# A change to a kernel

A Trainium2 kernel in raw Bass. Each change is traced through the code before it is run; then its result is given, and at the end why.

## The inputs

From the reference program:

~~~python
kernel_name = 'mk_recurrent_d2_jaxref_r8_4ca49e'
~~~

The reference program's inputs, by name, type and shape:

~~~text
L0_attn_x: float32 [2, 1024, 256]
L0_attn_W_Q: float32 [256, 256]
L0_attn_W_K: float32 [128, 256]
L0_attn_W_V: float32 [128, 256]
L0_attn_W_O: float32 [256, 256]
L0_ffn_lut: float32 [16]
L0_ffn_gate_idx: int32 [688, 256]
L0_ffn_up_idx: int32 [688, 256]
L0_ffn_down_idx: int32 [256, 688]
L1_attn_Wx: float32 [256, 256]
L1_attn_Ww: float32 [256, 256]
L1_attn_bw: float32 [256]
L1_attn_Wk: float32 [256, 256]
L1_attn_Wv: float32 [256, 256]
L1_attn_Wr: float32 [256, 256]
L1_attn_Wout: float32 [256, 256]
L1_attn_gamma: float32 [256]
L1_attn_beta: float32 [256]
L1_ffn_gate_w: float32 [8, 256]
L1_ffn_expert_gate: float32 [8, 176, 256]
L1_ffn_expert_up: float32 [8, 176, 256]
L1_ffn_expert_down: float32 [8, 256, 176]
L1_ffn_shared_gate: float32 [352, 256]
L1_ffn_shared_up: float32 [352, 256]
L1_ffn_shared_down: float32 [256, 352]
~~~

## The kernel

This version passes the check below. Parts that the changes do not touch are left out, as marked.

~~~python
from contextlib import ExitStack
import concourse.bass as bass
from concourse import mybir
F32 = mybir.dt.float32
F32R = mybir.dt.float32r
BF16 = mybir.dt.bfloat16
I32 = mybir.dt.int32
U32 = mybir.dt.uint32
ALU = mybir.AluOpType
ACT = mybir.ActivationFunctionType
AX_X = mybir.AxisListType.X
AX_XY = mybir.AxisListType.XY
P = 128
B, S, E = 2, 1024, 256
# ... lines 15 to 17 left out
BLK = 512
NB = T // BLK
TPB = BLK // P
HEADS, G, HD = 16, 2, 16
KV = HEADS // G
HALF = HD // 2
NPART = 2
HI, LO = range(NPART)
Q_SLOTS = (HI, HI, LO)
K_SLOTS = (LO, HI, HI)
NROW = len(Q_SLOTS) * HD
NAUG = NROW + NPART
HEAD_ROWS = 64
NQK = 4
VW = 32
INTER = 688
LUT = 16
# ... lines 35 to 58 left out
        def at(name, shape, dt, offset):
            return nc.alloc_sbuf_tensor_at(name, shape, dt, offset=offset)
# ... lines 61 to 67 left out
        m.at, m.sem = at, sem
# ... lines 69 to 99 left out
def qkv_stage(nc, m, a):
    at, sem, bank = m.at, m.sem, m.bank
# ... lines 102 to 104 left out
    m.p0 = b
# ... lines 106 to 122 left out
    assert b <= nc.sbuf_usable_end, b
# ... lines 124 to 132 left out
    prod_q, prod_k, rot_ready, part_hi, part_lo = (
        local(n) for n in ("prod_q", "prod_k", "rot_ready", "part_hi", "part_lo"))
    kd_ready, kd_hi, kd_lo = local("kd_ready"), local("kd_hi"), local("kd_lo")
    m.kd_out = kd_out = local("kd_out")
    ones_ready = m.ones_ready = sem("ones_ready")
    part_out = m.part_out = [sem("part_out0"), sem("part_out1")]
    m.qk_in = [sem(f"qk_in{i}") for i in range(NQK)]
# ... lines 140 to 142 left out
    m.qk_at = nc.sbuf_usable_end // 32 * 32 - 2 * NQK * S * 4
    m.QS = [at(f"QS{i}", [P, S], F32R, m.qk_at + i * S * 4) for i in range(NQK)]
    m.KS = [at(f"KS{i}", [P, S], F32R, m.qk_at + (NQK + i) * S * 4) for i in range(NQK)]
    part_at = m.part_at = m.qk_at - 2 * 3 * NPART * BLK * 4
    assert b <= part_at, b
    part = at("part", [P, 2, 3, NPART, BLK], F32R, part_at)
    krot = [at("k_rotated0", [P, BLK], F32, m.rot_at + 2 * BLK * 4), at("k_rotated1", [P, BLK], F32, m.p0)]
    kd = at("k_diff", [P, BLK], F32, m.p0 + BLK * 4)
    kdl = at("k_diff_l", [P, BLK], F32R, m.p0 + BLK * 4)
    kdh = at("k_diff_h", [P, BLK], F32R, m.qkv_end)
    assert 2 * BLK * 4 <= KC * NQ * 4
    LOADS = m.LOADS = 2 * G
    def load_qk(queue, n, heads=range(G)):
        bb, kv = divmod(n, KV)
        q = n % NQK
        if n >= NQK:
            queue.wait_ge(m.s_ps, (n - NQK + 1) * (S // P) * (G * S // BLK))
        seq = slice(bb * S, (bb + 1) * S)
        for g in heads:
            rows = slice(g * HEAD_ROWS, g * HEAD_ROWS + NROW)
            queue.dma_start(m.KS[q][rows, :].bitcast(F32),
                            m.k_rows[kv * HD:(kv + 1) * HD, :, seq].rearrange("r s t -> (r s) t")).then_inc(m.qk_in[q], 16)
            queue.dma_start(m.QS[q][rows, :].bitcast(F32),
                            m.q_rows[(kv * G + g) * HALF:(kv * G + g + 1) * HALF, :, :, seq]
                            .rearrange("d u s t -> (d u s) t")).then_inc(m.qk_in[q], 16)
    m.load_qk = load_qk
    wh_ready = sem("wh_ready")
    OUTS = m.OUTS = 3 * NPART
# ... lines 171 to 174 left out
    def block_out(sp, tb):
        cols = slice(tb * BLK, (tb + 1) * BLK)
        for i in range(NPART):
            for u in range(3):
                if i == 0:
                    sp.wait_ge(part_hi, 3 * tb + u + 1)
                else:
                    sp.wait_ge(part_lo, 3 * tb + u + 1)
                if u < 2:
                    dst = m.q_rows[:, u, Q_AT[i], cols]
                else:
                    dst = m.k_rows[:, K_AT[i], cols]
                src = part[:, tb % 2, u, i, :].bitcast(F32).unsqueeze(1).broadcast_to([P, dst.shape[1], BLK])
                sp.dma_start(dst, src).then_inc(part_out[tb % 2], 16)
    def rotated(tb, u):
        return rot[:, u, :] if u < 2 else krot[tb % 2][:]
    def difference(pool, bb):
        pool.wait_ge(rot_ready, 6 * bb + 6)
        if bb >= 1:
            pool.wait_ge(kd_out, 32 * bb)
        nc.gpsimd.tensor_tensor(kd[:], krot[0][:], krot[1][:], ALU.subtract).then_inc(kd_ready, 1)
    def difference_high(act, bb):
        act.wait_ge(kd_ready, bb + 1)
        if bb >= 1:
            act.wait_ge(kd_out, 32 * bb)
# ... lines 200 to 203 left out
    def difference_out(sp, bb):
        sp.wait_ge(kd_hi, bb + 1)
        sp.wait_ge(kd_lo, bb + 1)
        for i, src in ((HI, kdh), (LO, kdl)):
            dst = m.kd_rows[:, K_AT[i], bb * BLK:(bb + 1) * BLK]
            sp.dma_start(dst, src[:].bitcast(F32).unsqueeze(1).broadcast_to([P, dst.shape[1], BLK])).then_inc(kd_out, 16)
    m.difference_out, m.difference_high = difference_out, difference_high
    def cut(act, tb):
        for u in range(3):
            act.wait_ge(rot_ready, 3 * tb + u + 1)
            if tb >= 2:
                act.wait_ge(part_out[tb % 2], 16 * OUTS * (tb // 2))
            nc.scalar.activation(part[:, tb % 2, u, 0, :], rotated(tb, u), ACT.Copy).then_inc(part_hi, 1)
    def take_v(act, tb):
        act.wait_ge(v_ps, tb + 1)
        act.wait_ge(const_ready, 2)
        for i in range(TPB):
            nc.scalar.activation(m.VS[:, tb * TPB + i, :, 0:HD],
                                 bank[V_BANK[tb]][:, i * P:(i + 1) * P].rearrange("p (k d) -> p k d", k=KV),
                                 ACT.Copy).then_inc(v_out, 1)
    def low_parts(pool, tb):
        for u in range(3):
            pool.wait_ge(part_hi, 3 * tb + u + 1)
            nc.gpsimd.tensor_tensor(part[:, tb % 2, u, 1, :], rotated(tb, u), part[:, tb % 2, u, 0, :],
                                    ALU.subtract).then_inc(part_lo, 1)
    def rope(dve, tb):
        pos = slice((tb % (S // BLK)) * BLK, (tb % (S // BLK) + 1) * BLK)
        if tb == 0:
            dve.wait_ge(tab_in, 64)
        if tb >= 1:
            dve.wait_ge(rot_ready, 3 * tb)
        dve.wait_ge(q_ps, tb + 1)
        nc.vector.tensor_tensor(prod[:, 0, :], bank[4][:], cos[:, pos], ALU.mult).then_inc(prod_q, 1)
        nc.vector.tensor_tensor(prod[:, 1, :], bank[5][:], sin[:, pos], ALU.mult).then_inc(prod_q, 1)
        nc.vector.tensor_tensor(prod[:, 2, :], bank[5][:], cos[:, pos], ALU.mult).then_inc(prod_q, 1)
        nc.vector.tensor_tensor(prod[:, 3, :], bank[4][:], sin[:, pos], ALU.mult).then_inc(prod_q, 1)
        dve.wait_ge(k_ps, tb + 1)
        nc.vector.tensor_tensor(prod[:, 4, :], bank[6][:], cosk[:, pos], ALU.mult).then_inc(prod_k, 1)
        nc.vector.tensor_tensor(prod[:, 5, :], bank[7][:], sink[:, pos], ALU.mult).then_inc(prod_k, 1)
        if tb >= 1:
            dve.wait_ge(part_lo, 3 * tb)
        dve.wait_ge(prod_q, 4 * tb + 4)
        nc.vector.tensor_tensor(rot[:, 0, :], prod[:, 0, :], prod[:, 1, :], ALU.subtract).then_inc(rot_ready, 1)
        nc.vector.tensor_tensor(rot[:, 1, :], prod[:, 2, :], prod[:, 3, :], ALU.add).then_inc(rot_ready, 1)
        dve.wait_ge(prod_k, 2 * tb + 2)
        if tb >= NB // 2:
            dve.wait_ge(kd_ready, 1)
        nc.vector.tensor_tensor(krot[tb % 2][:], prod[:, 4, :], prod[:, 5, :], ALU.add).then_inc(rot_ready, 1)
    m.block_out, m.part_lo = block_out, part_lo
    m.v_out, m.prod_q, m.prod_k = v_out, prod_q, prod_k
    def project_sync(sp):
        for g in range(NB):
            sp.dma_start(m.x[:, g * TPB:(g + 1) * TPB, :],
                         a["x"].rearrange("(n p) f -> p n f", p=P)[:, g * TPB:(g + 1) * TPB, :]).then_inc(x_in[g], 16)
        sp.dma_start(cos[:], a["cos"]).then_inc(tab_in, 16)
        sp.dma_start(sin[:], a["sin"]).then_inc(tab_in, 16)
        sp.dma_start(cosk[:], a["cosk"]).then_inc(tab_in, 16)
        sp.dma_start(sink[:], a["sink"]).then_inc(tab_in, 16)
        sp.dma_start(m.wo[:], a["wo"].rearrange("(c p) n -> p c n", p=P)).then_inc(m.wo_in, 16)
        for tb in range(S // BLK):
            block_out(sp, tb)
    def project_scalar(act):
        act.dma_start(m.ident[:], a["ident"]).then_inc(id_in, 16)
        act.dma_start(wraw[:], a["wqkv"].rearrange("(c p) n -> p c n", p=P)).then_inc(w_in, 16)
        act.wait_ge(w_in, 16)
        nc.scalar.activation(wh[:], wraw[:], ACT.Copy).then_inc(wh_ready, 1)
        def take_xt(g):
            for kc in range(KC):
                act.wait_ge(xt_ps, g * KC + kc + 1)
                nc.scalar.activation(m.xTh[:, kc, g * BLK:(g + 1) * BLK], bank[TURN_BANK[g] + kc][:],
                                     ACT.Copy).then_inc(xt_hi, 1)
        def scale(g):
            act.wait_ge(shift_ready, g + 1)
            if g >= 2:
                act.wait_ge(xt_ps, KC * (g - 1))
            for i in range(TPB):
                n = g * TPB + i
                nc.scalar.activation(xn[:, g % 2, i, :], m.x[:, n, :], ACT.Identity, bias=shift[:, n:n + 1],
                                     scale=m.rstd0[:, n:n + 1]).then_inc(xn_ready, 1)
        scale(0)
        scale(1)
        take_xt(0)
        take_xt(1)
        scale(2)
        scale(3)
        take_v(act, 0)
        cut(act, 0)
        take_xt(2)
        take_v(act, 1)
        cut(act, 1)
        take_xt(3)
        difference_high(act, 0)
        for i in range(2):
            act.wait_ge(part_out[i], 16 * OUTS)
# ... lines 298 to 306 stand in the diff
            pool.wait_ge(var_ready, 2 * (g + 1))
            nc.gpsimd.tensor_tensor(m.rstd0[:, g * TPB:(g + 1) * TPB], ve[:, g * TPB:(g + 1) * TPB], mhalf[:],
                                    ALU.pow).then_inc(rstd_ready, 1)
            pool.wait_ge(rstd_ready, g + 1)
            nc.gpsimd.tensor_tensor(shift[:, g * TPB:(g + 1) * TPB], nmean[:, g * TPB:(g + 1) * TPB],
                                    m.rstd0[:, g * TPB:(g + 1) * TPB], ALU.mult).then_inc(shift_ready, 1)
        nc.gpsimd.memset(mhalf[:], -0.5).then_inc(const_ready, 1)
        nc.gpsimd.memset(m.VS[:], 1.0).then_inc(const_ready, 1)
        for i in range(NQK - 1):
            nc.gpsimd.memset(m.KS[i][:].bitcast(F32), 1.0).then_inc(ones_ready, 1)
        inverse(0)
        pool.wait_ge(wh_ready, 1)
        nc.gpsimd.tensor_tensor(wl[:], wraw[:], wh[:], ALU.subtract).then_inc(w_ready, 1)
        inverse(1)
        inverse(2)
        inverse(3)
        nc.gpsimd.memset(m.KS[NQK - 1][:].bitcast(F32), 1.0).then_inc(ones_ready, 1)
        for bb in range(B):
            for tb in (2 * bb, 2 * bb + 1):
                low_parts(pool, tb)
            difference(pool, bb)
            difference_low(pool, bb)
    def project_vector(dve):
        def statistics(g):
            dve.wait_ge(x_in[g], 16)
            for i in range(g * TPB, (g + 1) * TPB):
                nc.vector.bn_stats(st[:, i, :], m.x[:, i, :]).then_inc(stats, 1)
            dve.wait_ge(stats, (2 * g + 1) * TPB)
            for i in range(g * TPB, (g + 1) * TPB):
                nc.vector.bn_aggr(m.mv[:, i, :], st[:, i, :]).then_inc(stats, 1)
            dve.wait_ge(stats, (2 * g + 2) * TPB)
            nc.vector.tensor_scalar(nmean[:, g * TPB:(g + 1) * TPB], m.mv[:, g * TPB:(g + 1) * TPB, 0], -1.0, None,
                                    ALU.mult).then_inc(var_ready, 1)
            nc.vector.tensor_scalar(ve[:, g * TPB:(g + 1) * TPB], m.mv[:, g * TPB:(g + 1) * TPB, 1], EPS, None,
                                    ALU.add).then_inc(var_ready, 1)
        def low(g):
            for kc in range(KC):
                dve.wait_ge(xt_hi, g * KC + kc + 1)
                cols = slice(g * BLK, (g + 1) * BLK)
                nc.vector.tensor_tensor(m.xTl[:, kc, cols], bank[TURN_BANK[g] + kc][:], m.xTh[:, kc, cols],
                                        ALU.subtract).then_inc(xt_lo, 1)
        statistics(0)
        statistics(1)
        low(0)
        statistics(2)
        low(1)
        statistics(3)
        rope(dve, 0)
        rope(dve, 1)
        low(2)
        low(3)
        rope(dve, 2)
        rope(dve, 3)
    def project_tensor(pe):
        pe.wait_ge(id_in, 16)
        def turn(g):
            pe.wait_ge(xn_ready, TPB * (g + 1))
            for kc in range(KC):
                if g == 2:
                    pe.wait_ge(xt_lo, KC + kc + 1)
                if g == 3:
                    pe.wait_ge(v_out, (kc + 1) * TPB)
                for i in range(TPB):
                    mm = nc.tensor.transpose(bank[TURN_BANK[g] + kc][:, i * P:(i + 1) * P], xn[:, g % 2, i, kc * P:(kc + 1) * P],
                                             m.ident[:])
                mm.then_inc(xt_ps, 1)
        def project_qk(tb):
            cols = slice(tb * BLK, (tb + 1) * BLK)
            pe.wait_ge(xt_lo, KC * (tb + 1))
            if tb == 0:
                pe.wait_ge(w_ready, 1)
            for j in range(4):
                if tb >= 1 and j == 0:
                    pe.wait_ge(prod_q, 4 * tb)
                if tb >= 1 and j == 2:
                    pe.wait_ge(prod_k, 2 * tb)
                mm = three(nc, bank[4 + j][:], [(wh[:, kc, j * P:(j + 1) * P], wl[:, kc, j * P:(j + 1) * P],
                                                 m.xTh[:, kc, cols], m.xTl[:, kc, cols]) for kc in range(KC)])
                if j == 1:
                    mm.then_inc(q_ps, 1)
                if j == 3:
                    mm.then_inc(k_ps, 1)
        turn(0)
        turn(1)
        project_qk(0)
        project_v(pe, 0)
        project_qk(1)
        turn(2)
        project_v(pe, 1)
        turn(3)
        project_qk(2)
        project_qk(3)
        project_v(pe, 2)
        project_v(pe, 3)
    def project_v(pe, tb):
        pe.wait_ge(xt_lo, KC * (tb + 1))
        for i in range(TPB):
            tok = slice(tb * BLK + i * P, tb * BLK + (i + 1) * P)
            mm = three(nc, bank[V_BANK[tb]][:, i * P:(i + 1) * P],
                       [(m.xTh[:, kc, tok], m.xTl[:, kc, tok], wh[:, kc, 4 * P:], wl[:, kc, 4 * P:])
                        for kc in range(KC)])
        mm.then_inc(v_ps, 1)
    m.project_sync, m.project_scalar, m.project_gpsimd, m.project_vector, m.project_tensor = (
        project_sync, project_scalar, project_gpsimd, project_vector, project_tensor)
def three(nc, out, operands, start=True, stop=True):
    n = len(operands)
    for i, (lh, ll, rh, rl) in enumerate(operands):
        nc.tensor.matmul(out, ll, rh, start=start and i == 0, stop=False)
        nc.tensor.matmul(out, lh, rl, start=False, stop=False)
        mm = nc.tensor.matmul(out, lh, rh, start=False, stop=stop and i == n - 1)
    return mm
def attention_stage(nc, m, a):
    at, sem, bank = m.at, m.sem, m.bank
    NG = B * KV
    NTT = S // P
    NJ = G * S // BLK
    NST = G * S // P
    b = m.p0
    QS, KS, qk_in, load_qk = m.QS, m.KS, m.qk_in, m.load_qk
    wtmp = at("lut_tmp", [P, 2, m.PIECE], F32, b); b += 2 * m.PIECE * 4
    LAG = 2
    NPT = LAG * NJ + 2
    pt = at("probs_t", [P, NPT, BLK], F32, b); b += NPT * BLK * 4
    m.probs_end = b
    b = m.p0 + 34304
    osb = at("o_sb", [P, 2, BLK], F32, b); b += 2 * BLK * 4
    m.ctxT = at("ctxT", [P, KC, T], F32, b); b += KC * T * 4
    m.after_ctx = b
    rec = at("rec_b", [P, 2, S], F32, b); b += 2 * S * 4
    mx = at("row_max", [P, 2, 32], F32, b); b += 2 * 32 * 4
    mT = at("row_max_t", [P, 32], F32, b); b += 32 * 4
    mres = at("max_res", [P, 1, 32], F32, b); b += 32 * 4
    mpt = at("max_parts", [P, NPART, 32], F32R, b); b += NPART * 32 * 4
    den = at("den", [P, NST], F32, b); b += NST * 4
    rden = at("rden", [P, NST], F32, b); b += NST * 4
    m.p1 = b = max(b, m.qkv_end)
    NLUT, NPIECE, PIECE = m.NLUT, m.NPIECE, m.PIECE
    idx = at("lut_idx", [P, NLUT], I32, b)
    down_at = b + KC * GUW * 4
    m.fh = at("ffn_h", [P, NLUT], F32R, b); b += NLUT * 4
    wsum_at = b
    wsum = at("lut_sum", [P, NLUT], F32, b)
    m.fl = at("ffn_l", [P, NLUT], F32R, b); b += NLUT * 4
    m.woh = at("wo_h", [P, KC, E], F32R, b); b += KC * E * 4
    m.wol = at("wo_l", [P, KC, E], F32R, b); b += KC * E * 4
# ... lines 452 to 462 stand in the diff
    max_ps, max_done, mt_done, mp_done, mp_out, m_in = (
        m.front_sem(n) for n in ("max_ps", "max_done", "mt_done", "mp_done", "mp_out", "m_in"))
    m.s_ps = sem("s_ps")
    s_ps, p_ready, pv_done, o_done = m.s_ps, sem("p_ready"), sem("pv_done"), sem("o_done")
    o_out, den_out, den_in, rden_ready, rden_out, rec_in, norm_done = (
        sem(n) for n in ("o_out", "den_out", "den_in", "rden_ready", "rden_out", "rec_in", "norm_done"))
    mres_done = sem("mres_done")
    relu_done = m.front_sem("relu_done")
    kd_in = [m.front_sem(f"kd_in{i}") for i in range(4)]
    gu_ps = m.gu_ps = sem("gu_ps")
    NEARLY = 2
    m.NEARLY = NEARLY
# ... lines 475 to 500 stand in the diff
        return SP[i % 3]
    def leave(sp, n):
        bb, kv = divmod(n, KV)
        sp.wait_ge(o_done, n + 1)
        ct, r = kv // 4, kv % 4 * G * HD
        sp.dma_start(m.den_rows[n].rearrange("(j s) -> j s", j=NJ),
                     osb[HD:P:32, n % 2, :]).then_inc(den_out, 16)
        for j in range(NJ):
            g, half = divmod(j, NJ // G)
            sp.dma_start(m.ctxT[r + g * HD:r + (g + 1) * HD, ct,
                                bb * S + half * BLK:bb * S + (half + 1) * BLK],
                         osb[32 * j:32 * j + HD, n % 2, :]).then_inc(o_out, 16)
        sp.wait_ge(den_out, 16 * (n + 1))
        if n >= 1:
            sp.wait_ge(rden_ready, n)
        sp.dma_start(den[:], m.den_rows[n].rearrange("(p c) -> p c", p=P)).then_inc(den_in, 16)
    def spread(sp, n):
        bb, kv = divmod(n, KV)
        r = kv % 4 * G * HD
        sp.wait_ge(rden_ready, n + 1)
        if n >= 1:
            sp.wait_ge(rec_in, 16 * G * n)
        sp.dma_start(m.rec_rows[n].rearrange("(p c) -> p c", p=P), rden[:]).then_inc(rden_out, 16)
        sp.wait_ge(rden_out, 16 * (n + 1))
        if n >= 8:
            sp.wait_ge(norm_done, n // 4 - 1)
        for g in range(G):
            sp.dma_start(rec[r + g * HD:r + (g + 1) * HD, (n // 4) % 2, :],
                         m.rec_rows[n, g * S:(g + 1) * S].rearrange("(o s) -> o s", o=1)
                         .broadcast_to([HD, S])).then_inc(rec_in, 16)
    def normalize(pool, c):
        bb, ct = divmod(c, KC)
        pool.wait_ge(o_out, 16 * NJ * 4 * (c + 1))
        pool.wait_ge(rec_in, 16 * G * 4 * (c + 1))
        v = m.ctxT[:, ct, bb * S:(bb + 1) * S]
        nc.gpsimd.tensor_tensor(v, v, rec[:, c % 2, :], ALU.mult).then_inc(norm_done, 1)
    def take_o(act, n):
        act.wait_ge(pv_done, NTT * NJ * (n + 1))
        if n >= 2:
            act.wait_ge(o_out, 16 * NJ * (n - 1))
            act.wait_ge(den_out, 16 * (n - 1))
        nc.scalar.activation(osb[:, n % 2, :], OB[:], ACT.Copy).then_inc(o_done, 1)
    def invert(dve, n):
        dve.wait_ge(den_in, 16 * (n + 1))
        if n >= 1:
            dve.wait_ge(rden_out, 16 * n)
        nc.vector.reciprocal(rden[:], den[:]).then_inc(rden_ready, 1)
    m.leave, m.spread, m.normalize, m.invert, m.NG = leave, spread, normalize, invert, NG
    m.norm_done = norm_done
    m.f_hi, m.f_lo, m.lut_add, m.wsum = f_hi, f_lo, lut_add, wsum
    def place_max(queue, n):
        queue.wait_ge(mp_done, NPART * (n + 1))
        for q in range(4):
            queue.dma_start(m.m_rows[n].rearrange("i (c q s) -> q c i s", q=4, s=32)[q],
                            mpt[32 * q:32 * q + NST, :, :].bitcast(F32)).then_inc(mp_out, 16)
        queue.wait_ge(mp_out, 64 * (n + 1))
        for g in range(G):
            queue.dma_start(QS[n % NQK][g * HEAD_ROWS + NROW:g * HEAD_ROWS + NAUG, :].bitcast(F32),
                            m.m_rows[n, :, g * S:(g + 1) * S]).then_inc(m_in, 16)
    def attend_sync(sp):
        m.project_sync(sp)
        for i in range(2):
            sp.wait_ge(m.part_out[i], 16 * m.OUTS)
        sp.wait_ge(m.ones_ready, NQK)
        m.difference_out(sp, 0)
# ... lines 566 to 588 stand in the diff
                leave(sp, n - 1)
            if n == 1:
                sp.wait_ge(max_done, 2 * NST)
                sp.dma_start(idx[:, KC * GUW:].rearrange("p (c n) -> p c n", c=NI),
# ... lines 593 to 599 stand in the diff
    def look_add(pool, k):
        c, v = divmod(k, LUT)
        if v == 0:
            return
        slot = c * (LUT - 1) + v - 1
        pool.wait_ge(lut_prod, k + 1)
        if slot >= 1:
            pool.wait_ge(lut_add, slot)
        w = wsum[:, c * PIECE:(c + 1) * PIECE]
        nc.gpsimd.tensor_tensor(w, w, wtmp[:, slot % 2, :], ALU.add).then_inc(lut_add, 1)
    def low_part(pool, c):
        cols = slice(c * PIECE, (c + 1) * PIECE)
        if c == 0:
            pool.wait_ge(f_hi, 1)
            nc.gpsimd.tensor_tensor(m.wol[:], m.wo[:], m.woh[:], ALU.subtract).then_inc(f_lo, 1)
        pool.wait_ge(f_hi, c + 2)
        nc.gpsimd.tensor_tensor(m.fl[:, cols], wsum[:, cols], m.fh[:, cols], ALU.subtract).then_inc(f_lo, 1)
    def max_parts(pool, n):
        pool.wait_ge(mt_done, n + 1)
        nc.gpsimd.tensor_scalar(mres[:, 0, :], mT[:], -1.0, None, ALU.mult).then_inc(mres_done, 1)
        pool.wait_ge(mres_done, n + 1)
        if n >= 1:
            pool.wait_ge(mp_out, 64 * n)
        nc.gpsimd.tensor_copy(mpt[:, 0, :], mres[:, 0, :]).then_inc(mp_done, 1)
        pool.wait_ge(mp_done, NPART * n + 1)
        nc.gpsimd.tensor_tensor(mpt[:, 1, :], mres[:, 0, :], mpt[:, 0, :], ALU.subtract).then_inc(mp_done, 1)
    def attend_gpsimd(pool):
        m.project_gpsimd(pool)
        max_parts(pool, 0)
        for n in range(NG):
            for k in range(4 * n, 4 * n + 4 if n < NG - 2 else LUT * NPIECE if n == NG - 2 else 0):
                look_add(pool, k)
                if n + 1 < NG and k == 4 * n + 1:
                    max_parts(pool, n + 1)
            if n % 4 == 1 and n > 4:
                low_part(pool, n // 4 - 1)
                normalize(pool, n // 4 - 1)
    def take_high(act, c):
        cols = slice(c * PIECE, (c + 1) * PIECE)
        act.wait_ge(lut_add, (c + 1) * (LUT - 1))
# ... lines 640 to 656 stand in the diff
                if n == 2:
                    act.wait_ge(m.wo_in, 16)
                    nc.scalar.activation(m.woh[:], m.wo[:], ACT.Copy).then_inc(f_hi, 1)
                else:
                    take_high(act, n // 4 - 1)
            for i in range(NTT * NJ):
                k = n * NTT * NJ + i
                if i == LAG * NJ - 1 and n >= 1:
                    take_o(act, n - 1)
                act.wait_ge(s_ps, k + 1)
                if k >= NPT:
                    act.wait_ge(pv_done, k - NPT + 1)
                if n == NG - 1 and i == NTT * NJ // 2:
                    take_high(act, NPIECE - 1)
# ... lines 671 to 677 stand in the diff
        nc.vector.memset(mx[:], 0.0).then_inc(mx_zero, 1)
        dve.wait_ge(mx_zero, 1)
        def row_max(n, i):
            k = n * NST + i
            dve.wait_ge(max_ps, k + 1)
            if i == 0 and n >= 2:
                dve.wait_ge(mt_done, n - 1)
            col = i % G * NTT + i // G
            out, j = mx[:, n % 2, col:col + 1], pair(k)
            if by_relu(k):
                dve.wait_ge(relu_done, relu_number(k) + 1)
                above = relus[k % 4 if k < FIRST else 0]
                nc.vector.tensor_tensor_reduce(above[:], bank[j + 1], above[:], 1.0, LOWEST, ALU.add, ALU.max,
                                               out).then_inc(max_done, 1)
            else:
                nc.vector.tensor_reduce(out, m.psum[:, j:j + 2, :], AX_XY, ALU.max).then_inc(max_done, 1)
        def turn_max(n):
            dve.wait_ge(max_done, NST * (n + 1))
            if n == 0:
                dve.wait_ge(m.part_lo, 3 * NB)
            if n >= 1:
                dve.wait_ge(mres_done, n)
            nc.vector.transpose(mT[:], mx[:, n % 2, :]).then_inc(mt_done, 1)
        def look_up(k):
            c, v = divmod(k, LUT)
            cols = slice(c * PIECE, (c + 1) * PIECE)
            if k == 0:
                dve.wait_ge(lut_in, 16)
                dve.wait_ge(idx_in, 16)
                dve.wait_ge(max_done, FIRST)
            if (c + 1) * PIECE > KC * GUW and v == 0:
                dve.wait_ge(idx_in, 32)
            slot = c * (LUT - 1) + v - 1
            if v >= 1 and slot >= 2:
                dve.wait_ge(lut_add, slot - 1)
            nc.vector.tensor_scalar(wsum[:, cols] if v == 0 else wtmp[:, slot % 2, :], idx[:, cols], float(v),
                                    lut[:, v:v + 1], ALU.is_equal, ALU.mult).then_inc(lut_prod, 1)
        for i in range(NST + AHEAD):
            row_max(i // NST, i % NST)
            if i == NST - 1:
                turn_max(0)
        for n in range(NG):
            for i in range(NST):
                k = (n + 1) * NST + AHEAD + i
                if k < NG * NST:
                    row_max(k // NST, k % NST)
                    if k % NST == NST - 1:
                        turn_max(k // NST)
                if i == 12 and n >= 1:
                    invert(dve, n - 1)
                if n < NG - 2 and i % 4 == 0:
                    look_up(4 * n + i // 4)
                elif n == NG - 2 and i % 2 == 1:
                    look_up(4 * n + i // 2)
        last = slice((NPIECE - 1) * PIECE, NLUT)
        dve.wait_ge(f_hi, NPIECE + 1)
        nc.vector.tensor_tensor(m.fl[:, last], wsum[:, last], m.fh[:, last], ALU.subtract).then_inc(f_lo, 1)
    def attend_tensor(pe):
        m.project_tensor(pe)
        pe.wait_ge(m.ones_ready, NQK)
        def rows(g, n):
            return slice(g * HEAD_ROWS, g * HEAD_ROWS + n)
        def maximum(k, h):
            if k >= NG * NST:
                return
            n, i = divmod(k, NST)
            if i == 0 and h == 0:
                pe.wait_ge(qk_in[n % NQK], 16 * m.LOADS * (n // NQK + 1))
            back = 4 if k < FIRST else 2
            if k >= back and h == 0:
                pe.wait_ge(max_done, k - back + 1)
            if k == 1 and h == 0:
                pe.wait_ge(m.v_out, NT)
            if k == 2 and h == 0:
                pe.wait_ge(m.prod_q, 4 * NB)
                pe.wait_ge(m.prod_k, 2 * NB)
            st, g = divmod(i, G)
            keys = KS[n % NQK][rows(g, NROW), h * BLK:(h + 1) * BLK]
            if by_relu(k) and h == 0:
                q = diff_tile(n)
                pe.wait_ge(kd_in[q], 32 if n < 2 else 16 * (n // 2))
                keys = KD[q][rows(g, NROW), :]
            mm = nc.tensor.matmul(bank[pair(k) + h], QS[n % NQK][rows(g, NROW), st * P:(st + 1) * P], keys,
                                  start=True, stop=True)
            if h == 1:
                mm.then_inc(max_ps, 1)
        def scores(n, t, i):
            k = (n * NTT + t) * NJ + i
            g, half = divmod(paired(n, t)[i], NJ // G)
            if t == 0 and i == 0:
                pe.wait_ge(m_in, 16 * G * (n + 1))
            if k >= 3:
                pe.wait_ge(p_ready, k - 2)
            nc.tensor.matmul(ring(k)[:], KS[n % NQK][rows(g, NAUG), t * P:(t + 1) * P],
                             QS[n % NQK][rows(g, NAUG), half * BLK:(half + 1) * BLK],
                             start=True, stop=True).then_inc(s_ps, 1)
        def weigh(n, t):
            bb, kv = divmod(n, KV)
            for i in range(NJ):
                k = (n * NTT + t) * NJ + i
                j = paired(n, t)[i]
                pe.wait_ge(p_ready, k + 1)
                if t == 0 and i == 0 and n >= 1:
                    pe.wait_ge(o_done, n)
                nc.tensor.matmul(OB[32 * j:32 * (j + 1), :], m.VS[:, bb * NTT + t, kv, :], pt[:, k % NPT, :],
                                 start=(t == 0), stop=(t == NTT - 1)).then_inc(pv_done, 1)
        fh = m.fh[:, 0:KC * GUW].rearrange("p (c n) -> p c n", c=KC)
        fl = m.fl[:, 0:KC * GUW].rearrange("p (c n) -> p c n", c=KC)
        first = slice(0, BLK)
        def up_two(j):
            c, r = divmod(j, 6)
            w, r = divmod(r, 3)
            if j == 0:
                pe.wait_ge(f_hi, NPIECE)
                pe.wait_ge(f_lo, NPIECE)
                pe.wait_ge(max_done, NG * NST)
# ... lines 794 to 802 left out
        for k in range(FIRST):
            maximum(k, 0)
            maximum(k, 1)
        for n in range(NG):
            for t in range(NTT):
                k = (n + 1) * NST + AHEAD + G * t
# ... lines 809 to 820 left out
                early = n * NTT + t - (NG * NTT - 6 * NEARLY)
                if early >= 0:
                    up_two(early)
        for t in range(NTT - LAG, NTT):
            weigh(NG - 1, t)
    m.attend_sync, m.attend_gpsimd, m.attend_scalar, m.attend_vector, m.attend_tensor = (
        attend_sync, attend_gpsimd, attend_scalar, attend_vector, attend_tensor)
    m.take_o, m.pv_done, m.PV_ALL = take_o, pv_done, NG * NTT * NJ
def ffn_stage(nc, m, a):
    at, sem, bank = m.at, m.sem, m.bank
# ... lines 831 to 842 left out
    b = max(b, m.probs_end)
    sg = at("f_silu", [P, 2, BLK], F32, b); b += 2 * BLK * 4
    m.xb = at("x_norm2", [P, NT, E], F32, m.after_ctx - KC * T * 4)
    assert b <= m.after_ctx - KC * T * 4
    zero = at("zero_rows", [P, E], F32, b); b += E * 4
    unused = at("unused_marks", [P, NTL, 4], F32, b); b += NTL * 16
    assert b <= m.after_ctx - KC * T * 4
# ... lines 850 to 854 left out
    assert b <= m.p1
# ... lines 856 to 869 left out
    assert b <= nc.sbuf_usable_end, b
# ... lines 871 to 906 left out
    def ffn_sync(sp):
        m.attend_sync(sp)
        m.leave(sp, m.NG - 1)
        m.spread(sp, m.NG - 1)
# ... lines 911 to 921 left out
        sp.dma_start(x_rows[:, :, 0:E], zero[:].unsqueeze(1).broadcast_to([P, NTL, E])).then_inc(zero_out, 16)
# ... lines 923 to 928 left out
    def ffn_gpsimd(pool):
        m.attend_gpsimd(pool)
        m.normalize(pool, m.NG // 4 - 1)
# ... lines 932 to 937 left out
    def ffn_scalar(act):
# ... lines 939 to 943 left out
        for tb in range(NB):
            for c, (i0, n) in enumerate(pieces):
# ... lines 946 to 952 left out
                if k == 0:
                    m.take_o(act, m.NG - 1)
# ... lines 955 to 974 left out
    def ffn_vector(dve):
# ... lines 976 to 981 left out
        for tb in range(NB):
            for c, (i0, n) in enumerate(pieces):
# ... lines 984 to 986 left out
                if k == 2:
                    m.invert(dve, m.NG - 1)
# ... lines 989 to 1085 left out
        for tb in range(NB):
# ... lines 1087 to 1146 left out
def time_mix_scales(nc, m):
    at, sem = m.at, m.sem
# ... lines 1149 to 1184 left out
    def scale_k(pool, s, g):
# ... lines 1186 to 1194 left out
        nc.gpsimd.tensor_tensor(k[:, :, 0, :], k[:, :, 0, :],
                                t[:, :, 1].unsqueeze(2).broadcast_to([P, S // (2 * s), s]),
                                ALU.mult).then_inc(k_done, 1)
    def scale_r(dve, l, g):
# ... lines 1199 to 1211 left out
        if 2 <= l <= SMALL:
# ... lines 1213 to 1216 left out
            nc.vector.tensor_tensor(v, t.unsqueeze(1).unsqueeze(3).broadcast_to([P, NH, S // (2 * s), s]), v,
# ... lines 1218 to 1223 left out
        nc.vector.tensor_tensor(v[:, :, 1, :], v[:, :, 1, :],
                                t[:, :, 0].unsqueeze(2).broadcast_to([P, S // (2 * s), s]),
# ... lines 1226 to 1236 left out
def time_mix_in_stage(nc, m, a):
    at, sem, bank = m.at, m.sem, m.bank
# ... lines 1239 to 1243 left out
    assert b <= m.l0 + 2 * KC * T * 4
    b = m.p3
    yh = at("y_h", [P, KC, T], F32R, b); b += KC * T * 4
    assert b <= m.after_ctx - KC * T * 4
# ... lines 1248 to 1253 left out
    assert b <= (nc.sbuf_usable_end - WN * 4) // 32 * 32 - 9 * NT * NE * 4
    b = (nc.sbuf_usable_end - WN * 4) // 32 * 32
    xt = at("x_norm_t", [P, KC, BLK], F32, b); b += KC * BLK * 4
    assert b <= m.w1
# ... lines 1258 to 1263 left out
    before = at("before", [P, P + NE], F32, b); b += (P + NE) * 4
# ... lines 1265 to 1274 left out
    assert b <= m.w1 + 6 * KC * E * 4
# ... lines 1276 to 1279 left out
    assert b <= m.wout_at
# ... lines 1281 to 1290 left out
    assert b <= nc.sbuf_usable_end, b
# ... lines 1292 to 1375 left out
    with nc.Block() as block:
# ... lines 1377 to 1452 left out
        def _(dve):
# ... lines 1454 to 1466 left out
            def wide(v):
                return v.unsqueeze(2).broadcast_to([P, NT, NE])
            def route(step):
# ... lines 1470 to 1491 left out
                elif step in (7, 13):
                    ins = tt(v[:], q[:], rank[:].unsqueeze(1).broadcast_to([P, NT, NE]), ALU.mult)
# ... lines 1494 to 1510 left out
            def place(step):
# ... lines 1512 to 1518 left out
                elif step == 1:
                    dve.wait_ge(rk_ps, 2)
                    ins = tt(rt["s1"][:].rearrange("p n e -> p (n e)").rearrange("p (e k) -> p e k", e=NE),
                             tile_at[:, 0:NT].unsqueeze(1).broadcast_to([P, NE, NT]),
                             bank[7][:, NT * NE:NT * NE + NE].unsqueeze(2).broadcast_to([P, NE, NT]), ALU.is_lt)
# ... lines 1524 to 1526 left out
                elif step == 3:
                    ins = tt(w88[:], tri8[:], tiles[:].unsqueeze(1).broadcast_to([P, 2 * NE, NE]), ALU.mult)
                elif step == 4:
                    ins = red(ends[:], w88[:], AX_X, ALU.add)
                elif step == 5:
                    ins = tt(rt["s1"][:], bank[7][:, 0:NT * NE].rearrange("p (n e) -> p n e", e=NE),
                             ends[:, NE:].unsqueeze(1).broadcast_to([P, NT, NE]), ALU.add)
# ... lines 1534 to 1542 left out
                elif step == 12:
                    ins = tt(le[:], ends[:, 0:NE].unsqueeze(1).broadcast_to(by_tile),
                             tile_at[:].unsqueeze(2).broadcast_to(by_tile), ALU.is_le)
# ... lines 1546 to 1707 left out
def time_mix_stage(nc, m, a):
    at, sem, bank = m.at, m.sem, m.bank
# ... lines 1710 to 1721 left out
    assert b <= m.rt_at, b
# ... lines 1723 to 1791 left out
    def mix_scalar(act):
# ... lines 1793 to 1805 left out
        for g in range(NCH):
            for h in range(NH):
                other = slice((1 - h) * LD, (2 - h) * LD)
                nc.scalar.activation(R2[g][other, h, :], m.ident1[other, 0:1].broadcast_to([LD, S]), ACT.Copy,
# ... lines 1810 to 1817 left out
        for g in range(NCH):
            act.wait_ge(lev_ps, 2 * ((g + 2) % NCH + 1))
            nc.scalar.activation(A[g][:].rearrange("p n t -> p (n t)"), m.ident1[:, 0:1].broadcast_to([P, NS * CH]),
# ... lines 1821 to 1894 left out
    def mix_vector(dve):
        def take_level(l, g):
            k = l * NCH + g
            if l <= 1:
                dve.wait_ge(lev_ps, 2 * g + l + 1)
                w = bank[2 * g + l][:, 0:NS].unsqueeze(2).broadcast_to([P, NS, QB])
                if l == 0:
                    nc.vector.tensor_tensor(AD[g][:], w, diag[:].unsqueeze(1).broadcast_to([P, NS, QB]),
                                            ALU.mult).then_inc(lev_take, 1)
                else:
                    dve.wait_ge(lev_take, 2 * g + 1)
                    nc.vector.copy_predicated(AD[g][:], masks[:, 1, :].unsqueeze(1).broadcast_to([P, NS, QB]),
# ... lines 1907 to 1910 left out
            if l <= SMALL:
                dve.wait_ge(lev_take, k - NCH + 1)
                nc.vector.copy_predicated(AD[g][:], masks[:, l, :].unsqueeze(1).broadcast_to([P, NS, QB]),
# ... lines 1914 to 2108 left out
def experts_stage(nc, m, a):
    at, sem, bank = m.at, m.sem, m.bank
# ... lines 2111 to 2119 left out
    assert b <= m.p3
    wh, wl = m.wh, m.wl
    y = at("y_token", [P, 2, NT, E], F32, m.p3)
    assert 2 * NT * E <= NE * EW
# ... lines 2124 to 2133 left out
    assert b <= m.raw_at
# ... lines 2135 to 2169 left out
    assert NTL % AT_ONCE == 0
# ... lines 2171 to 2521 left out
def kernel(**inputs):
# ... lines 2523 to 2547 left out
    def no_entry(v, n):
        return np.full((n, v.shape[1]), LUT, v.dtype)
# ... lines 2550 to 2566 left out
    before = np.concatenate([(tile[:, None] < tile[None, :]) & (expert[:, None] == expert[None, :]),
                             expert[:, None] == np.arange(NE)[None, :]], 1).astype(np.float32)
# ... lines 2569 to 2573 left out
    arrays = dict(
# ... lines 2575 to 2577 left out
        cos=cos, sin=sin, cosk=cos_k, sink=sin_k, wo=i["L0_attn_W_O"].T, lut=i["L0_ffn_lut"],
# ... lines 2579 to 2595 left out
~~~

## The check

Each version is built for the chip and then run in the instruction-level simulator with its race detector on. The run must end, and the outputs must be finite and agree with the reference within bounds. A version can fail by a data race, a semaphore race, a deadlock, NaN or inf, wrong values, a read of memory that it has not written, or a refusal by the build. The simulator fills memory that was never written with NaN and refuses most reads of bytes that still belong to an earlier tile.

## Change 1, to the kernel above

~~~diff
--- before.py
+++ after.py
@@ -298,9 +298,11 @@
         act.wait_ge(ones_ready, NQK)
         m.load_qk(act, 0, (1,))
         cut(act, 2)
+        act.wait_ge(kd_out, 32)
+        m.load_diff(act, 0)
         take_v(act, 2)
         take_v(act, 3)
-    m.cut = cut
+        cut(act, 3)
     def project_gpsimd(pool):
         def inverse(g):
             pool.wait_ge(const_ready, 1)
@@ -452,11 +454,11 @@
     m.w1 = b
     KD = [at(f"KD{i}", [P, BLK], F32R, o) for i, o in enumerate((down_at, down_at + BLK * 4, m.probs_end, b))]
     b += BLK * 4
-    lut = at("lut", [P, LUT], F32, b); b += LUT * 4
+    lut = at("lut", [P, LUT], F32, m.probs_end + 2 * BLK * 4)
     assert b <= m.qk_at, b
     relus = [at(f"relu{i}", [P, BLK], F32, o) for i, o in enumerate(
         (m.probs_end + BLK * 4, down_at + 2 * BLK * 4, wsum_at, wsum_at + BLK * 4))]
-    assert m.probs_end + 2 * BLK * 4 <= m.p0 + 34304 and wsum_at + 2 * BLK * 4 <= m.part_at
+    assert m.probs_end + 2 * BLK * 4 + LUT * 4 <= m.p0 + 34304 and wsum_at + 2 * BLK * 4 <= m.part_at
     lut_in, idx_in, lut_prod, lut_add, f_hi, f_lo = (
         sem(n) for n in ("lut_in", "idx_in", "lut_prod", "lut_add", "f_hi", "f_lo"))
     mx_zero = sem("mx_zero")
@@ -475,26 +477,27 @@
     AHEAD = 10
     def paired(n, t):
         return (2, 3, 0, 1) if (n + 1) * NST + AHEAD + G * t < NG * NST else (2, 0, 3, 1)
-    FIRST = NST + AHEAD
+    FIRST, PLAIN = NST + AHEAD, 4
     def pair(k):
         return 2 * (k % 4) if k < FIRST else 2 * (k % 2)
     def by_relu(k):
-        return k < FIRST or k % 4 == 3
+        return PLAIN <= k < FIRST or k % 4 == 3 and k >= FIRST
     def relu_number(k):
-        return k if k < FIRST else FIRST + (k - FIRST) // 4
+        return k - PLAIN if k < FIRST else FIRST - PLAIN + (k - FIRST) // 4
     def diff_tile(n):
         return n if n < 2 else 2 + n % 2
-    def load_diff(sp, n):
+    def load_diff(queue, n):
         bb, kv = divmod(n, KV)
         q = diff_tile(n)
         if n == 2:
-            sp.wait_ge(m.prod_k, 2 * NB)
+            queue.wait_ge(m.prod_k, 2 * NB)
         if n >= 4:
-            sp.wait_ge(max_done, (n - 1) * NST)
+            queue.wait_ge(max_done, (n - 1) * NST)
         for g in range(G) if n < 2 else (1,):
-            sp.dma_start(KD[q][g * HEAD_ROWS:g * HEAD_ROWS + NROW, :].bitcast(F32),
+            queue.dma_start(KD[q][g * HEAD_ROWS:g * HEAD_ROWS + NROW, :].bitcast(F32),
                          m.kd_rows[kv * HD:(kv + 1) * HD, :, bb * BLK:(bb + 1) * BLK].rearrange("r s t -> (r s) t")
                          ).then_inc(kd_in[q], 16)
+    m.load_diff = load_diff
     SP = bank[4:7]
     OB = bank[7]
     def ring(i):
@@ -566,23 +569,24 @@
         load_qk(sp, 0, (0,))
         load_qk(sp, 1)
         sp.wait_ge(m.kd_out, 32)
-        for n in range(2):
-            load_diff(sp, n)
-        for n in range(2, NQK):
-            load_qk(sp, n)
+        load_diff(sp, 1)
+        load_qk(sp, 2)
+        sp.dma_start(lut[:], a["lut"].rearrange("(o s) -> o s", o=1).broadcast_to([P, LUT])).then_inc(lut_in, 16)
         sp.dma_start(idx[:, 0:KC * GUW].rearrange("p (c n) -> p c n", c=KC),
                      a["gu_idx"].rearrange("(c p) n -> p c n", p=P)).then_inc(idx_in, 16)
-        m.block_out(sp, NB // 2)
         load_diff(sp, 2)
         place_max(sp, 0)
-        m.block_out(sp, NB // 2 + 1)
+        load_qk(sp, NQK - 1)
+        for tb in range(NB // 2, NB):
+            m.block_out(sp, tb)
         m.difference_out(sp, 1)
-        for i in range(2):
-            sp.wait_ge(m.part_out[i], 16 * m.OUTS * NB // 2)
-        sp.wait_ge(m.kd_out, 64)
-        sp.dma_start(lut[:], a["lut"].rearrange("(o s) -> o s", o=1).broadcast_to([P, LUT])).then_inc(lut_in, 16)
-        load_diff(sp, 3)
         for n in range(NG):
+            if n == 0:
+                place_max(sp, 1)
+                for i in range(2):
+                    sp.wait_ge(m.part_out[i], 16 * m.OUTS * NB // 2)
+                sp.wait_ge(m.kd_out, 64)
+                load_diff(sp, 3)
             if n >= 1:
                 if n + NQK - 1 < NG:
                     load_qk(sp, n + NQK - 1)
@@ -593,7 +597,7 @@
                              a["down_idx"].rearrange("(c p) n -> p c n", p=P)).then_inc(idx_in, 16)
             if 2 <= n < NG - 2:
                 load_diff(sp, n + 2)
-            if n + 1 < NG:
+            if 1 <= n < NG - 1:
                 place_max(sp, n + 1)
             if n >= 1:
                 spread(sp, n - 1)
@@ -640,17 +644,14 @@
         nc.scalar.activation(m.fh[:, cols], wsum[:, cols], ACT.Copy).then_inc(f_hi, 1)
     def part_above(act, k):
         act.wait_ge(max_ps, k + 1)
-        if k == 0:
+        if k == PLAIN:
             act.wait_ge(m.prod_k, 2 * NB)
         nc.scalar.activation(relus[k % 4 if k < FIRST else 0][:], bank[pair(k)], ACT.Relu).then_inc(relu_done, 1)
     def attend_scalar(act):
         m.project_scalar(act)
-        part_above(act, 0)
-        part_above(act, 1)
-        m.cut(act, NB - 1)
-        for k in range(2, FIRST):
+        for k in range(PLAIN, FIRST):
             part_above(act, k)
-            if k == 12:
+            if k == NST - 1:
                 m.difference_high(act, 1)
         for n in range(NG):
             if n == 2 or n >= 5 and n % 4 == 1:
@@ -671,7 +672,7 @@
                 nc.scalar.activation(pt[:, k % NPT, :], ring(k)[:], ACT.Exp,
                                      scale=float(E) ** -0.5).then_inc(p_ready, 1)
                 unit = (n + 1) * NST + AHEAD + G * (i // NJ) + 1
-                if i % NJ == NJ - 1 and unit < NG * NST and by_relu(unit):
+                if i % NJ == 1 and unit < NG * NST and by_relu(unit):
                     part_above(act, unit)
     def attend_vector(dve):
         m.project_vector(dve)
~~~

### Trace

1. The diff, hunk by hunk.
- `project_scalar`: after `cut(act, 2)` it adds a `kd_out` wait of 32, `load_diff(act, 0)` and a final `cut(act, 3)`. It touches KD[0], kd_in0 and part slot 1.
- `lut` moves from `b` to `m.probs_end + 4096`, and the assert grows by 64 bytes.
- `PLAIN = 4`: `by_relu`, `relu_number` and `load_diff` (now `queue`) change.
- `attend_sync`: `lut` is loaded early, `place_max(0)` and `load_qk(3)` precede `block_out(2)`, `block_out(3)` and `difference_out(1)`. The waits for part_out and kd_out 64 move into n == 0, after `place_max(sp, 1)`.
- `place_max(n + 1)` is limited to 1 <= n < 15.
- `part_above` and `attend_scalar`: relus start at k = 4, and `difference_high(1)` comes at k = 15.
- `part_above` in the main loop moves from `i % NJ == 3` to 1.

2. Constants: NB=4, KV=8, NG=16, NTT=8, NJ=4, NST=16, AHEAD=10, FIRST=26, NPT=10. Look-ups run to 4*14 + 8 = 64 = LUT*NPIECE, so NPIECE = 4.

3. Relu counts. k = 4..25 gives numbers 0..21. k = 27 gives 22 + 0 and k = 31 gives 23. ACT issues exactly k = 4..25, then 27, 31, and so on, and DVE waits `relu_number(k) + 1`. The counts match. k = 0..3 use KS for both halves, and `tensor_reduce` reads banks 2k and 2k+1. `maximum(4)` waits `max_done` 1 before it writes banks 0 and 1. Closed.

4. Are the relu buffers reused safely? `part_above(8)` rewrites relus[0] after `max_ps` 9. `maximum(8)` waited `max_done` 5, so row 4 was read. Its first use, at k = 4, waits `prod_k` 8. k = 31 rewrites relus[0] after `maximum(31)` waited `max_done` 30. Closed.

5. Does ACT hang at the start? `act.wait_ge(kd_out, 32)` needs `difference_out(0)` on SP. That needs kd_hi 1 (`difference_high(act, 0)`, earlier on ACT), kd_lo 1 (Pool), part_out 96 each (blocks 0 and 1) and ones_ready 4. None needs a later ACT instruction. `cut(3)` needs rot_ready 12, and `rope(3)` does not need ACT beyond `take_xt(3)`. Closed.

6. Does `difference_high(1)` at k = 15 close a cycle? Pool's `difference_low(1)` precedes `max_parts(0)`. ACT reaches k = 15 with max_ps 16, which needs max_done 12, kd_in0 32 (loaded by ACT) and qk_in0. DVE's `turn_max(0)` needs part_lo 12, which Pool gives before `difference(1)`. No cycle.

7. `place_max(1)` before the kd_out wait: it needs mp_done 4, so `max_parts(1)`, which follows `look_add(1)`. That needs lut_prod 2, so `look_up(1)`, which needs lut_in 16, idx_in 16 and max_done 26. Both DMAs are issued earlier on SP, so there is no hang. `part_above` at i % 4 == 1 leaves p_ready at 4t+2, enough for all scores up to 4t+4 (`p_ready` k-2). The exact PE interleaving is in left-out lines, but this count leaves room for the whole tile t.

8. Is the new `lut` address dead when the DMA lands? If `NLUT` is 2*1376 + 6*256 = 4288, then PIECE = 1072, probs_end = p0 + 8576 + 20480 = p0 + 29056, and `lut` is p0+33152..33216, within 34304. The projection layout there is left out. KD[2] and relus[0] beside it wait for `prod_k` 8; the `lut` DMA does not. Nothing printed settles this place.

9. What did the old `lut` load gate? Before, SP ran part_out, `sp.wait_ge(m.kd_out, 64)`, and only then the `lut` DMA. So `dve.wait_ge(lut_in, 16)` in `look_up(0)` also held back every look-up until `difference_out(1)` had landed. Now `lut` goes out before `load_diff(2)`, `place_max(0)` and `difference_out(1)`.

10. Which bytes do look-ups write? For v >= 1 the output is `wtmp[:, slot % 2, :]`, and `wtmp` is at `b = m.p0`. k = 1 gives c=0, v=1, slot 0, so bytes p0 to p0 + PIECE*4, about 4288. `kdl` is at `m.p0 + BLK * 4`, so p0+2048..p0+4096. They overlap. Even with a different padding, any PIECE above 512 overlaps, and four pieces of 512 would be only 2048 entries, fewer than the gate/up part alone, which is KC times 2*INTER wide.

11. Who reads `kdl` last? `difference_out(1)` does, by `sp.dma_start(dst, src[:].bitcast(F32)...).then_inc(kd_out, 16)` with src = kdl. By `kd_out`, its reads are known finished only at 64. The Trainium skill's DMA page makes the full completion semaphore the ordering a kernel has.

12. Is `look_up(1)` ordered after that by another chain? DVE runs it at n = 0, i = 4, after row_max(30). Its chain holds max_done, relu_done 23, lut_in, idx_in and mt_done, plus perhaps m_in 32 through PE scores. `m_in` comes from `place_max(sp, 0)`, which precedes `load_qk(3)`, both block_outs (12 DMAs) and `difference_out(1)` on SP. The write to slot 0 has no lut_add wait, since `slot >= 2` is false.

13. Could the n == 0 waits help? They stand after `place_max(sp, 1)`, which by step 7 needs `look_up(1)` finished. So kd_out 64 is awaited causally after the write. The remaining printed kd_out waits are for 32. Left-out lines 809 to 820 are on PE and unchanged; nothing printed has PE wait for kd_out. Nothing orders the DVE write with the DMA read. If the write comes first, the low part of the second batch's difference rows is spoiled as well.

14. Remaining places. `load_diff(3)` still follows part_out and kd_out 64. idx[:, KC*GUW:] still waits max_done 32, so KD[0], KD[1] and relus[1] are finished. `place_max` covers n = 0, 1 and then 2..15, each once. The early `wsum` write also lost the part_out gate; whether it reaches `part_at` depends on left-out addresses.

15. Weighing. Counts, banks and progress hold. The `lut` address is undecided. The unordered pair `wtmp` slot 0 (DVE, `look_up(1)`) against `kdl` (SP DMA, `difference_out(1)`) exists on every schedule, because `lut_in`, which had passed SP's `kd_out` 64 wait on to DVE, now comes from a load that goes out before `difference_out(1)`. The forecast is a data race in SBUF.

Verdict before the run: it fails with a data race (chance of passing: 7 in 100).

### Result

The version failed with a data race.

~~~text
RaceCondition: Single-core race (core 0)
WRITE(lut_tmp_86) without proper synchronization with prior op READ(k_diff_l_84) that updates kd_out to 64, but this WRITE only waited on kd_out >= 32. The prior op is SDMA packets on HWDGE queue of SP (qSPDynamicHW) engines 0,1,2,3,4,5,6,7,8,9,10,11,12,13,14,15 (#61 on engine 0).
Prior Instruction I-288 :  SP DMACopy out=[dt.float32@kd_rows_set+512:[[3072, 128], [1, 512]]] in=[dt.float32@k_diff_l_84_set:[[512, 128], [1, 512]]] queue=qSPDynamicHW mode=Copy oob_is_err=True cce_op=AluOpType.bypass single_packet=False ant_dge_precooked=True  update:S[kd_out]+=16
Current Instruction I-3555 : DVE TensorScalarPtr out=[dt.float32@lut_tmp_86_set:[[2160, 128], [1, 1080]]] in=[dt.int32@lut_idx_97_set:[[4320, 128], [1, 1080]], 1, dt.float32@lut_107_set+1:[[16, 128], [1, 1]]] op0=AluOpType.is_equal reverse0=False op1=AluOpType.mult reverse1=False apply_transpose=False is_tensor_scalar_addr=False is_scalar_tensor_tensor=False is_tensor_tensor_scan=False negate_second_output=False  update:S[lut_prod]++1
~~~

## Trying a fix

Steps 9 to 13 found this: lut_tmp_86 is `wtmp`, k_diff_l_84 is `kdl`, I-3555 is the look-up, I-288 the read ending at kd_out 64. `look_up(0)` must itself wait for that read; the lost part_out gate, left open in step 14, returns there too.

~~~diff
--- before.py
+++ after.py
@@ -704,4 +704,7 @@
             cols = slice(c * PIECE, (c + 1) * PIECE)
             if k == 0:
+                dve.wait_ge(m.kd_out, 64)
+                for i in range(2):
+                    dve.wait_ge(m.part_out[i], 16 * m.OUTS * NB // 2)
                 dve.wait_ge(lut_in, 16)
                 dve.wait_ge(idx_in, 16)
~~~

The waits order every look-up after all reads of `kdl` and `part`, at the full counts 64 and 192. SP issues those DMAs before `place_max(sp, 1)`, and their producers need no look-up, so no cycle arises. The early `lut` load and the order around `place_max` stay. The left-out layout under the new `lut` address remains the main risk, though the run got past that load without a complaint. Chance of passing: 77 in 100.

The patched version passed the check.

The run confirms that waits in `look_up(0)` close the reported race without a deadlock; on a chip it was not run. The patch cures the fault but adds more order than the message asked for. `look_up(0)` writes `wsum`, not `wtmp`, so it gives up any overlap of that look-up with the last block and difference DMAs. So the try's "must itself wait" was too strong: by the code, the `kd_out` wait under `k == 1`, where `wtmp` is first written, is enough for the reported pair. Whether the `part_out` waits are needed rests on left-out addresses.

## Why change 1 failed

What decides is that a compute engine may overwrite a DMA's source only once it knows that DMA's reads to be finished, such as by a wait for its full completion count, made by the engine itself or passed on to it by another queue. The simulator's message shows that the write had waited for 32 where the read ends at 64, and the Trainium skill's DMA page agrees. Before the change, SP's waits ahead of the `lut` DMA gave that order to DVE through `lut_in`.

On a chip the DMA could read look-up products as low parts of the key differences, so a chip can be harmed; that is not run.

The trace in hindsight. The forecast was right, by the right cause. Steps 9 to 13 decided it.

Step 8 put "PIECE = 1072" under an if; it is 1080, so `probs_end` is p0 + 29120 and `lut` is p0 + 33216 to 33280, still below 34304. Step 10's "about 4288" is 4320 bytes. The overlap stands with either.

Step 5 is wrong that `rope(3)` needs nothing of ACT beyond `take_xt(3)`. It waits for `part_lo` 9, so for `low_parts(2)` and `part_hi` 9, which `cut(act, 2)` gives after `take_xt(3)`. That `cut` still stands before `cut(act, 3)` on ACT, so the step's conclusion holds.

Step 8 left a doubt about the `lut` address. The patched version keeps that address and the early load, and the simulator reported nothing there. The patched version does not settle step 14's doubt about the early `wsum` write, because it puts the `part_out` waits back before it. Step 7 rested partly on left-out PE lines; the patched version finished with that order.

To carry over. When a DMA load moves earlier past waits on its queue, list what its completion semaphore had ordered for the consumers, and check the bytes they read or write for other uses, by a DMA or an engine, that only those waits had kept in order.
